# A change to a kernel

A Trainium2 kernel in raw Bass. Each change is traced through the code before it is run; then its result is given, and at the end why.

## The inputs

From the reference program:

~~~python
kernel_name = 'mk_decoder_preln_d1_seqx_r2_cf2df2'
~~~

The reference program's inputs, by name, type and shape:

~~~text
x: float32 [8, 100, 512]
ctx_1024: float32 [8, 722, 512]
L0_attn_wq: float32 [512, 512]
L0_attn_bq: float32 [512]
L0_attn_wk: float32 [512, 512]
L0_attn_bk: float32 [512]
L0_attn_wv: float32 [512, 512]
L0_attn_bv: float32 [512]
L0_attn_wg: float32 [512, 512]
L0_attn_bg: float32 [512]
L0_attn_wo: float32 [512, 512]
L0_attn_bo: float32 [512]
L0_attn_wd: float32 [16, 512]
L0_attn_bd: float32 [16]
L0_attn_gamma: float32 [512]
L0_attn_beta: float32 [512]
L0_xattn_Wq: float32 [512, 512]
L0_xattn_bq: float32 [512]
L0_xattn_Wk: float32 [512, 512]
L0_xattn_bk: float32 [512]
L0_xattn_Wv: float32 [512, 512]
L0_xattn_bv: float32 [512]
L0_xattn_Wo: float32 [512, 512]
L0_xattn_bo: float32 [512]
L0_ffn_W_base: float32 [512, 512]
L0_ffn_b_base: float32 [512]
L0_ffn_W_enc: float32 [8, 512, 128]
L0_ffn_b_enc: float32 [8, 128]
L0_ffn_W_dec: float32 [8, 128, 512]
L0_ffn_b_dec: float32 [8, 512]
L0_ffn_W_down: float32 [8, 512, 64]
L0_ffn_b_down: float32 [8, 64]
L0_ffn_W_up: float32 [8, 64, 512]
L0_ffn_b_up: float32 [8, 512]
L0_ffn_connected_idx: int32 [8]
~~~

## The kernel

This version passes the check below. Parts that the changes do not touch are left out, as marked.

~~~python
from contextlib import ExitStack
import numpy as np
import concourse.bass as bass
from concourse import mybir
F32 = mybir.dt.float32
F16 = mybir.dt.float16
I32 = mybir.dt.int32
ALU = mybir.AluOpType
ACT = mybir.ActivationFunctionType
AX = mybir.AxisListType
B, T, E = 8, 100, 512
H, HD = 16, 32
S = 722
P = 128
C = E // P
HPC = P // HD
# ... lines 17 to 22 left out
SP_ = KT * P
# ... lines 24 to 33 left out
KPLANES = (0, 1, 0)
# ... lines 35 to 38 left out
class Chain:
    def __init__(self, eng, sem, per):
        self.eng, self.sem, self.per, self.item, self.n = eng, sem, per, 0, 0
    def start(self, item):
        self.item, self.n = item, 0
    def step(self, ins):
        self.n += 1
        assert self.n <= self.per
        ins.then_inc(self.sem, 1)
# ... lines 48 to 61 stand in the diff
        sem = lambda name: ctx.enter_context(nc.semaphore("a_" + name))
        ps = ctx.enter_context(nc.psum_tensor("a_ps", [P, 8, 512], F32))
        NST = 3
        stage = sb("stage", [P, NST, C, E], F32)
        x = sb("x", [T, B, E], F32)
        wa = {w: sb(w, [P, 2, C, E], F16) for w in WEIGHTS_A}
        wsplit = {**wa, **keep.wb}
# ... lines 69 to 129 left out
        QK = [(w, oc, hf) for w in range(2) for oc in range(C) for hf in range(2)]
# ... lines 131 to 156 left out
        def _(pool):
# ... lines 158 to 162 left out
            pool.memset(vbuf[:, :, :, HD:HD + 1], WS).then_inc(s_init, 1)
            pool.memset(ones[:, :], 1.0).then_inc(s_init, 1)
            pool.wait_ge(s_const, 16 * 8)
            for u in range(NQ):
# ... lines 167 to 169 left out
                pool.tensor_tensor(qcos[:, u % 2].rearrange("p (b t) -> p b t", t=T),
                                   qraw[:, u % 2].rearrange("p (b t) -> p b t", t=T),
                                   cos[:, None, :].broadcast_to((P, HALF, T)), ALU.mult).then_inc(s_cs, 1)
# ... lines 173 to 180 left out
        def _(act):
# ... lines 182 to 194 left out
            def raw(u):
                w, oc, hf = QK[u]
# ... lines 197 to 200 left out
                act.activation(qraw[:, u % 2], ps[:, 2 + u % 2, 0:NT], ACT.Identity,
                               bias=keep.cols[:, w * C + oc:w * C + oc + 1]).then_inc(s_raw, 1)
# ... lines 203 to 240 left out
        def _(dve):
            chain = Chain(dve, s_rs, 1 + RSQRT_STEPS)
            def weight_lo(i):
                dve.wait_ge(s_whi, i + 1)
                w = wsplit[ALLW[i]]
                dve.scalar_tensor_tensor(out=w[:, 1], in0=stage[:, i % NST], scalar=WS, in1=w[:, 0],
                                         op0=ALU.mult, op1=ALU.subtract).then_inc(s_wlo, 1)
# ... lines 248 to 258 left out
            for b in range(B):
                if b >= 2:
                    dve.wait_ge(s_tp, b - 1)
                dve.tensor_scalar(ntok[:, b % 2], x[:, b], mv[:, b, 0:1], rstd[:, b:b + 1],
                                  ALU.subtract, ALU.mult).then_inc(s_ntok, 1)
# ... lines 264 to 269 left out
            dve.tensor_scalar(keep.cols[:, :], keep.cols[:, :], WS, None, ALU.mult).then_inc(s_dv, 1)
            def rotate(u):
# ... lines 272 to 275 left out
                dve.tensor_tensor(v, v, sin[:, None, :].broadcast_to((P, HALF, T)), ALU.mult).then_inc(s_sn, 1)
# ... lines 277 to 280 left out
                dve.tensor_tensor(qrot[:, u % 2], qsw[:, u % 2], qcos[:, u % 2], ALU.add).then_inc(s_rot, 1)
            def vg(b):
                dve.wait_ge(s_vhi, b + 1)
                dve.tensor_tensor(vbuf[:, b % 2, :, HD + 1:VW], ps[0:T, 4 + b % 2, :].rearrange("t (h w) -> t h w", w=HD),
                                  vbuf[:, b % 2, :, 0:HD], ALU.subtract).then_inc(s_vlo, 1)
# ... lines 286 to 288 left out
                dve.scalar_tensor_tensor(out=gpre[:, b % 2], in0=ps[0:T, 6 + b % 2, :], scalar=1.0 / WS,
                                         in1=bgr[0:T], op0=ALU.mult, op1=ALU.add).then_inc(s_gpre, 1)
            def gate(b):
# ... lines 292 to 294 left out
                dve.scalar_tensor_tensor(out=gout[:, b % 2], in0=gth[:, b % 2], scalar=1.0, in1=gpre[:, b % 2],
                                         op0=ALU.add, op1=ALU.mult).then_inc(s_gout, 1)
# ... lines 297 to 303 left out
            dve.tensor_scalar(dec[:, 0], ps[0:H, 0, 0:B], 1.0 / T, bd[:, 0:1], ALU.mult, ALU.add).then_inc(s_dv, 1)
            dve.wait_ge(s_da, 1)
            dve.tensor_scalar(dec[:, 1], dec[:, 1], 1.0, None, ALU.add).then_inc(s_dv, 1)
# ... lines 307 to 309 left out
            dve.tensor_scalar(dec[:, 0], dec[:, 3], -1.0 / 32.0, 1.0, ALU.mult, ALU.add).then_inc(s_dv, 1)
            dve.wait_ge(s_da, 3)
            dve.tensor_scalar(dec[:, 2], dec[:, 1], 1.0 / SC, None, ALU.mult).then_inc(s_dv, 1)
            dve.wait_ge(s_dv, 6)
            dve.tensor_tensor(decx[:, :, :], keep.ident[0:H, None, 0:H].broadcast_to((H, B, H)),
                              dec[:, 2, :, None].broadcast_to((H, B, H)), ALU.mult).then_inc(s_dv, 1)
# ... lines 316 to 318 left out
        def _(pe):
            pe.wait_ge(s_const, 16 * 8)
            for b in range(B):
# ... lines 322 to 324 left out
                for c in range(C):
                    mm = pe.transpose(ps[:, b % 2, c * T:(c + 1) * T], ntok[:, b % 2, c * P:(c + 1) * P],
                                      keep.ident[0:T, 0:T])
                mm.then_inc(s_tp, 1)
            pe.wait_ge(s_init, 3)
            def qk(u):
                w, oc, hf = QK[u]
# ... lines 332 to 352 left out
            for c in range(C):
                mm = pe.matmul(ps[0:H, 0, 0:B], wdT[:, c, :], nmean[:, c, :], start=(c == 0), stop=(c == C - 1))
            mm.then_inc(s_dp, 1)
# ... lines 356 to 359 left out
def passes(pe, out, stationary, moving, chunks=C, start=True, stop=True):
    steps = [(c, a, b) for c in range(chunks) for a, b in PASSES]
    for i, (c, a, b) in enumerate(steps):
        mm = pe.matmul(out, stationary(a, c), moving(b, c), start=(start and i == 0),
                       stop=(stop and i == len(steps) - 1))
    return mm
class Names:
# ... lines 367 to 415 stand in the diff
    for task in tasks:
        if task[0] in kinds:
            at[task] = n
            n += each.get(task[0], 1)
    return at, n
class Iteration:
    def __init__(self, b, par, cross=True, nxt=True, nxt2=True, tail=True):
        self.b, self.par = b, par
        self.tasks = schedule(cross, nxt, nxt2, tail)
# ... lines 425 to 430 stand in the diff
LAST = [Iteration(6, 0, nxt2=False), Iteration(7, 1, nxt=False, nxt2=False),
        Iteration(8, 0, cross=False, nxt=False, nxt2=False)]
def before(it):
    last = [i for i in FIRST + LAST if isinstance(it.b, int) and i.b == it.b - 1]
    return list((last[0] if last else FULL).pj)
def pj_base(it):
    if isinstance(it.b, int):
        return sum(i.pj_n for i in FIRST if i.b < it.b) + FULL.pj_n * max(0, min(it.b - LOOP_FROM, LOOP_TO - LOOP_FROM)) \
            + sum(i.pj_n for i in LAST if i.b < it.b)
    return it.b * FULL.pj_n + (sum(i.pj_n for i in FIRST) - LOOP_FROM * FULL.pj_n)
def run(eng, body):
    for it in FIRST:
# ... lines 443 to 446 left out
    for it in LAST:
        body(it)
def phase_b(nc, d, keep):
    assert FULL.pj_n % 2 == 0 and FULL.st_n % 3 == 0 and all(i.pj_n % 2 == 0 for i in FIRST + LAST)
    with ExitStack() as ctx:
        sb = lambda name, shape, dt: ctx.enter_context(nc.sbuf_tensor("b_" + name, shape, dt))
        sem = lambda name: ctx.enter_context(nc.semaphore("b_" + name))
        ps = ctx.enter_context(nc.psum_tensor("b_ps", [P, 8, 512], F32))
        PJ, ST, MX, PV = 0, 2, 5, 7
# ... lines 456 to 462 left out
        kring = sb("kring", [P, 2, 2, S], F16)
        kst = sb("kst", [P, H, SP_], F16)
        v2 = sb("v2", [P, 2, KT, H, VW], F16)
        qst = sb("qst", [P, 2, H, P], F16)
# ... lines 467 to 480 left out
        sph = sb("sph", [T, 2, GROUP, P], F16)
        spl = sb("spl", [T, 2, GROUP, P], F16)
        sraw = sb("sraw", [T, H, VW], F32)
        og = sb("og", [T, H, HD], F32)
        tmp = sb("tmp", [T, H, HD], F32)
        small = sb("small", [T, 6, H], F32)
        bn = sb("bn", [T, 6], F32)
        mv = sb("mv", [T, 2], F32)
        ln = sb("ln", [T, 3], F32)
        turned = sb("turned", [P, 2, C, P], F16)
        q2 = sb("q2", [P, 2, C, T], F16)
        o2 = sb("o2", [T, H, HD], F32)
        rec2 = sb("rec2", [T, H], F32)
        oturned = sb("oturned", [P, 2, C, P], F16)
        x2 = sb("x2", [T, E], F32)
        s_const, s_init, s_initd = sem("rows_in"), sem("init"), sem("init_dve")
        s_cst = [sem(f"context_in{i}") for i in range(2)]
# ... lines 498 to 504 stand in the diff
        st_ready, st_free = sem("scores_ready"), sem("scores_used")
        s_p32, s_pl = sem("probs"), sem("probs_lo")
        pv_done, pv_free = sem("output_done"), sem("output_bank_free")
        s_tch, s_thi, s_tlo = sem("tail_chain"), sem("tail_hi"), sem("tail_lo")
        s_x1b = sem("x1_with_bias")
        s_x2, s_x2out = sem("x2"), sem("x2_stored")
        s_self = [sem(n) for n in ("self_q_in", "self_k_in", "self_v_in", "self_gate_in", "self_x_in")]
        s_bias, s_smax, s_ssub, s_sexp = sem("self_biased"), sem("self_max"), sem("self_shifted"), sem("self_probs")
        s_shi, s_slo, s_sout = sem("self_probs_hi"), sem("self_probs_lo"), sem("self_output")
        s_nch, s_mch = sem("self_norm_chain"), sem("self_group_norm_chain")
        s_scaled, s_affine, s_gated = sem("self_scaled"), sem("self_affine"), sem("self_gated")
        s_gam = sem("self_times_gamma")
        s_xb = sem("x_with_bias")
        s_ghi, s_glo = sem("self_turned_hi"), sem("self_turned_lo")
        s_x1, s_lch, s_n2 = sem("x1"), sem("ln2_chain"), sem("ln2")
        s_nhi, s_nlo, s_q2hi, s_q2lo = sem("ln2_turned_hi"), sem("ln2_turned_lo"), sem("query_hi"), sem("query_lo")
        NORM_STEPS, GROUP_STEPS, LN_STEPS, TAIL_STEPS = 5, 5 + RSQRT_STEPS, 3 + RSQRT_STEPS, 4
        block = ctx.enter_context(nc.Block())
# ... lines 523 to 534 stand in the diff
                sp.dma_start(rows[name][:, :], d["rows"][r:r + 1, :].broadcast_to((T, E))).then_inc(s_const, 16)
            sp.wait_ge(s_init, 1)
            def context(m, piece):
# ... lines 538 to 568 stand in the diff
                        sp.wait_ge(s_q2lo, C * it.n + C)
                        for g in range(3):
# ... lines 571 to 579 stand in the diff
        def _(pool):
            pool.memset(kst[:, :, :].bitcast(F32), 0.0).then_inc(s_init, 1)
            pool.wait_ge(s_init, 1)
            pool.memset(kst[96:97, :, 0:S], MS).then_inc(s_init, 1)
            pool.wait_ge(s_init, 2)
            pool.memset(qst[:, :, :, :].bitcast(F32), 0.0).then_inc(s_init, 1)
            pool.memset(v2[:, :, :, :, HD:HD + 1], WS).then_inc(s_init, 1)
            pool.wait_ge(s_const, 16 * 6)
            def split(m, piece, par):
                c, hf = piece // 2, piece % 2
                dst = ch[:, par, :, c, hf * SH:(hf + 1) * SH]
                pool.wait_ge(s_chi, NCX * m + piece + 1)
                pool.tensor_tensor(dst[:, 1], cst[:, hf], dst[:, 0], ALU.subtract).then_inc(s_clo, 1)
            for piece in range(NCX):
                split(0, piece, 0)
            def body(it):
                st_base, n = FULL.st_n * it.b, it.n
                for task, arg in it.tasks:
                    if task == "c":
                        split(it.b + 2, arg, it.par)
                    elif task == "S":
                        for t in range(2):
                            pool.wait_ge(st_free, st_base + it.st[("S", arg)] + t + 1)
                            half = slice(t * KT // 2, (t + 1) * KT // 2)
                            pool.tensor_tensor(pl[:, arg % 2, half, 0:T], p32[:, (2 * arg + t) % 3],
                                               ph[:, arg % 2, half, 0:T], ALU.subtract).then_inc(s_pl, 1)
# ... lines 606 to 612 stand in the diff
                        pool.wait_ge(s_gam, n + 1)
                        pool.tensor_tensor(flat, flat, rows["beta"][:, :], ALU.add).then_inc(s_affine, 1)
                    elif task == "nturn":
                        pool.wait_ge(s_n2, n + 1)
                        pool.tensor_tensor(x1[:, it.npar], x1[:, it.npar], rows["xbo"][:, :], ALU.add).then_inc(s_x1b, 1)
            run(pool, body)
        @block.scalar
        def _(act):
            act.wait_ge(s_init, 4)
            act.wait_ge(s_initd, 5)
            def context_hi(m, piece, par):
                c, hf = piece // 2, piece % 2
                act.wait_ge(s_cst[hf], 16 * (C * m + c + 1))
                act.activation(ch[:, par, 0, c, hf * SH:(hf + 1) * SH], cst[:, hf], ACT.Copy).then_inc(s_chi, 1)
            for piece in range(NCX):
                context_hi(0, piece, 0)
            def body(it):
                base, st_base, b, n = pj_base(it), FULL.st_n * it.b, it.b, it.n
                for task, arg in it.tasks:
                    if task == "c":
                        if arg == 0:
                            after(act, s_vlo, NVU * n)
                            after(act, s_klo, NKU * n)
                        context_hi(b + 2, arg, it.par)
                        continue
                    bank = PJ + it.pj.get((task, arg), 0) % 2
                    ready = base + it.pj.get((task, arg), 0) + 1
                    if task == "k":
                        oc, hf = arg // 2, arg % 2
# ... lines 642 to 650 stand in the diff
                        act.wait_ge(pj_ready, ready)
                        if arg == 0:
                            after(act, pv_done, H * b)
                        m = P if arg < KT - 1 else LASTK
                        act.activation(v2[0:m, it.npar, arg, :, 0:HD], ps[0:m, bank, :].rearrange("p (h w) -> p h w", w=HD),
                                       ACT.Copy).then_inc(s_vhi, 1)
                    elif task == "W":
                        act.wait_ge(st_ready, st_base + it.st[(task, arg)] + 1)
                        act.activation(qst[96:97, it.par, GROUP * arg:GROUP * (arg + 1), 0:T],
                                       ps[96:97, ST + it.st[(task, arg)] % 3, 0:GROUP * T].rearrange("p (h t) -> p h t", t=T),
                                       ACT.Copy).then_inc(st_free, 1)
                    elif task == "S":
                        for t in range(2):
                            use = it.st[(task, arg)] + t
                            src = ps[:, ST + use % 3, 0:KT // 2 * T].rearrange("p (k t) -> p k t", t=T)
                            act.wait_ge(st_ready, st_base + use + 1)
                            after(act, s_pl, 2 * H * b + 2 * arg + t - 2)
                            act.activation(p32[:, (2 * arg + t) % 3], src, ACT.Exp, scale=SC).then_inc(s_p32, 1)
                            if t == 0:
# ... lines 670 to 677 stand in the diff
                    elif task == "strans":
                        act.wait_ge(pj_ready, ready)
                        if arg >= 2 or not isinstance(n, int) or n > 0:
                            act.wait_ge(s_sout, NG * n + arg - 1)
                        act.activation(sph[:, arg % 2, :, 0:T], ps[0:T, bank, 0:GROUP * T].rearrange("p (h t) -> p h t", t=T),
                                       ACT.Copy).then_inc(s_shi, 1)
                    elif task in ("sturn", "nturn", "ttrans"):
                        dst, s = {"sturn": (turned, s_ghi), "nturn": (turned, s_nhi), "ttrans": (oturned, s_thi)}[task]
                        act.wait_ge(pj_ready, ready)
                        act.activation(dst[:, 0, :, 0:T], ps[:, bank, 0:C * T].rearrange("p (c t) -> p c t", t=T),
                                       ACT.Copy).then_inc(s, 1)
                    elif task == "nproj":
                        act.wait_ge(pj_ready, ready)
                        after(act, s_qst, 16 * QST_DMAS * n)
                        for oc in range(C):
                            act.activation(q2[:, 0, oc], ps[:, bank, oc * T:(oc + 1) * T], ACT.Identity,
                                           bias=cols[:, 2 * C + oc:2 * C + oc + 1]).then_inc(s_q2hi, 1)
            run(act, body)
        @block.vector
        def _(dve):
            dve.memset(wrow[:, :, :].bitcast(F32), 0.0).then_inc(s_initd, 1)
            dve.memset(mean_w[:, :], 1.0 / (T * HD)).then_inc(s_initd, 1)
# ... lines 700 to 711 left out
            norm, group = Chain(dve, s_nch, NORM_STEPS), Chain(dve, s_mch, GROUP_STEPS)
            lnorm, tail = Chain(dve, s_lch, LN_STEPS), Chain(dve, s_tch, TAIL_STEPS)
            ogf = og[:, :, :].rearrange("t h w -> t (h w)")
            spread = lambda v: v[:, :, None].broadcast_to((T, H, HD))
            def softmax_out(chain, raw, rec, out, bias):
# ... lines 717 to 719 left out
                chain.step(dve.tensor_tensor(out, out, bias.rearrange("t (h w) -> t h w", w=HD), ALU.add))
            def body(it):
                base, st_base, b, n = pj_base(it), FULL.st_n * it.b, it.b, it.n
                for task, arg in it.tasks:
                    bank = PJ + it.pj.get((task, arg), 0) % 2
                    ready = base + it.pj.get((task, arg), 0) + 1
                    if task == "k":
                        oc, hf = arg // 2, arg % 2
                        cut = slice(hf * SH, (hf + 1) * SH)
                        dve.wait_ge(s_khi, NKU * n + arg + 1)
                        dve.scalar_tensor_tensor(out=kring[:, oc % 2, 1, cut], in0=ps[:, bank, 0:SH],
                                                 scalar=cols[:, 3 * C + oc:3 * C + oc + 1], in1=kring[:, oc % 2, 0, cut],
                                                 op0=ALU.add, op1=ALU.subtract).then_inc(s_klo, 1)
                    elif task == "v":
                        m = P if arg < KT - 1 else LASTK
                        dve.wait_ge(s_vhi, NVU * n + arg + 1)
                        dve.tensor_tensor(v2[0:m, it.npar, arg, :, HD + 1:VW], ps[0:m, bank, :].rearrange("p (h w) -> p h w", w=HD),
                                          v2[0:m, it.npar, arg, :, 0:HD], ALU.subtract).then_inc(s_vlo, 1)
# ... lines 738 to 744 stand in the diff
                        if arg >= 1:
                            dve.wait_ge(st_ready, st_base + it.st[(task, arg - 1)] + 1)
                        else:
                            after(dve, st_ready, st_base)
                        dve.tensor_scalar(wrow[:, :, 96], mx[:, GROUP * arg:GROUP * (arg + 1)], -1.0 / MS, None,
                                          ALU.mult).then_inc(w_ready, 1)
                    elif task == "O":
                        if arg % GROUP == GROUP - 1:
                            g = arg // GROUP
                            dve.wait_ge(pv_done, H * b + arg + 1)
                            if g == 0:
                                after(dve, s_tch, TAIL_STEPS * (b - 1))
                            dve.tensor_copy(osb[:, GROUP * g:GROUP * (g + 1)],
                                            ps[0:T, PV, 0:GROUP * VW].rearrange("p (h w) -> p h w", w=VW)).then_inc(pv_free, 1)
                    elif task == "tnorm":
                        dve.wait_ge(pv_free, NG * b)
                        after(dve, s_tlo, b - 1)
                        tail.start(b - 1)
# ... lines 763 to 769 left out
                    elif task == "tproj":
                        dve.wait_ge(pj_ready, ready)
                        dve.wait_ge(s_x1b, b)
                        after(dve, s_x2out, 16 * (b - 1))
                        dve.scalar_tensor_tensor(out=x2[:, :], in0=ps[0:T, bank, :], scalar=1.0 / WS,
                                                 in1=x1[:, it.npar], op0=ALU.mult, op1=ALU.add).then_inc(s_x2, 1)
                    elif task == "sscore":
                        dve.wait_ge(pj_ready, ready)
                        if arg == 0:
                            after(dve, s_slo, NG * n)
                        for j in range(GROUP):
                            h = GROUP * arg + j
                            ins = dve.scalar_tensor_tensor(out=sc[:, h], in0=keep.pd[:, :], scalar=keep.ld[:, bass.ds(n * H + h, 1)],
                                                           in1=ps[0:T, bank, j * T:(j + 1) * T], op0=ALU.mult, op1=ALU.add)
                        ins.then_inc(s_bias, 1)
                    elif task == "ssoft":
                        dve.wait_ge(s_bias, NG * (n + 1))
# ... lines 787 to 790 left out
                    elif task == "strans":
                        dve.wait_ge(s_shi, NG * n + arg + 1)
                        dve.tensor_tensor(spl[:, arg % 2, :, 0:T], ps[0:T, bank, 0:GROUP * T].rearrange("p (h t) -> p h t", t=T),
                                          sph[:, arg % 2, :, 0:T], ALU.subtract).then_inc(s_slo, 1)
                    elif task == "sout":
                        dve.wait_ge(pj_ready, ready)
                        dve.tensor_copy(sraw[:, GROUP * arg:GROUP * (arg + 1)],
                                        ps[0:T, bank, 0:GROUP * VW].rearrange("p (h w) -> p h w", w=VW)).then_inc(s_sout, 1)
                    elif task == "snorm":
                        dve.wait_ge(s_sout, NG * (n + 1))
                        norm.start(n)
                        softmax_out(norm, sraw, small[:, 0], og[:, :, :], rows["bv"][:, :])
                        norm.step(dve.tensor_reduce(small[:, 1], og[:, :, :], AX.X, ALU.add))
                    elif task == "smean":
                        group.start(n)
                        dve.wait_ge(pj_ready, ready)
                        group.step(dve.tensor_copy(small[:, 2], ps[0:T, bank, 0:H]))
                        group.step(dve.tensor_tensor(og[:, :, :], og[:, :, :], spread(small[:, 2]), ALU.subtract))
                        group.step(dve.tensor_tensor(tmp[:, :, :], og[:, :, :], og[:, :, :], ALU.mult))
                        group.step(dve.tensor_reduce(small[:, 3], tmp[:, :, :], AX.X, ALU.add))
# ... lines 811 to 818 stand in the diff
                        dve.scalar_tensor_tensor(out=ogf, in0=ogf, scalar=0.5, in1=gate[:, :], op0=ALU.mult,
                                                 op1=ALU.mult).then_inc(s_gated, 1)
                    elif task == "sproj":
                        dve.wait_ge(pj_ready, ready)
                        dve.wait_ge(s_xb, n + 1)
                        after(dve, s_x2, n - 1)
                        dve.scalar_tensor_tensor(out=x1[:, it.npar], in0=ps[0:T, bank, :], scalar=1.0 / WS,
                                                 in1=xr[:, :], op0=ALU.mult, op1=ALU.add).then_inc(s_x1, 1)
                        dve.wait_ge(s_x1, n + 1)
                        lnorm.start(n)
                        lnorm.step(dve.bn_stats(bn[:, :], x1[:, it.npar]))
# ... lines 830 to 836 stand in the diff
                        for oc in range(C):
                            dve.wait_ge(s_q2hi, C * n + C)
                            ins = dve.scalar_tensor_tensor(out=q2[:, 1, oc], in0=ps[:, bank, oc * T:(oc + 1) * T],
                                                           scalar=cols[:, 2 * C + oc:2 * C + oc + 1], in1=q2[:, 0, oc],
                                                           op0=ALU.add, op1=ALU.subtract).then_inc(s_q2lo, 1)
            run(dve, body)
        def last_read(it, use):
            order = list(it.pj)
            b, n = it.b, it.n
            if use < 0:
                if isinstance(b, int) and b == FIRST[0].b:
                    return s_init, 0
                order, b, n = before(it), b - 1, n - 1
            task, arg = order[use]
            return {"k": (s_klo, NKU * n + arg + 1), "v": (s_vlo, NVU * n + arg + 1), "sscore": (s_bias, NG * n + arg + 1),
                    "strans": (s_slo, NG * n + arg + 1), "sout": (s_sout, NG * n + arg + 1),
                    "smean": (s_mch, GROUP_STEPS * n + 1), "svar": (s_mch, GROUP_STEPS * n + 5),
                    "sturn": (s_glo, n + 1), "sproj": (s_x1, n + 1), "nturn": (s_nlo, n + 1), "nproj": (s_q2lo, C * n + C),
                    "ttrans": (s_tlo, b), "tproj": (s_x2, b)}[task]
        @block.tensor
        def _(pe):
            pe.wait_ge(s_init, 4)
            pe.wait_ge(s_initd, 5)
            def body(it):
                base, st_base, b, n = pj_base(it), FULL.st_n * it.b, it.b, it.n
                for task, arg in it.tasks:
                    use = it.pj.get((task, arg))
                    if use is not None:
                        bank = PJ + use % 2
                        s, value = last_read(it, use - 2)
                        after(pe, s, value)
                    if task == "k":
                        oc, hf = arg // 2, arg % 2
                        pe.wait_ge(s_clo, NCX * (n + 1))
                        passes(pe, ps[:, bank, 0:SH], lambda p, c: wb["xWk"][:, p, c, oc * P:(oc + 1) * P],
                               lambda p, c: ch[:, it.npar, p, c, hf * SH:(hf + 1) * SH]).then_inc(pj_ready, 1)
                    elif task == "v":
                        m = P if arg < KT - 1 else LASTK
                        pe.wait_ge(s_clo, NCX * (n + 1))
                        passes(pe, ps[0:m, bank, :], lambda p, c: ch[:, it.npar, p, c, arg * P:arg * P + m],
                               lambda p, c: wb["xWv"][:, p, c, :]).then_inc(pj_ready, 1)
# ... lines 878 to 885 stand in the diff
                                           kst[0:96, arg, hf * SH:(hf + 1) * SH], start=True, stop=True)
                        mm.then_inc(mx_ready, 1)
                    elif task == "W":
                        pe.wait_ge(w_ready, NG * b + arg + 1)
                        u = it.st[(task, arg)]
                        after(pe, st_free, st_base + u - 2)
                        for j in range(GROUP):
                            mm = pe.matmul(ps[:, ST + u % 3, j * T:(j + 1) * T], wrow[:, j, :], ident16[:, :],
                                           start=True, stop=True)
                        mm.then_inc(st_ready, 1)
                    elif task == "S":
                        pe.wait_ge(st_free, st_base + it.st[("W", arg // GROUP)] + 1)
                        for t in range(2):
                            u = it.st[(task, arg)] + t
# ... lines 900 to 907 stand in the diff
                            pe.wait_ge(s_vlo, NVU * (b + 1))
                        if arg % GROUP == 0:
                            after(pe, pv_free, NG * b + arg // GROUP)
                        pe.wait_ge(s_pl, 2 * H * b + 2 * arg + 2)
                        out = ps[:, PV, (arg % GROUP) * VW:(arg % GROUP + 1) * VW]
                        for kt in range(KT):
                            m = P if kt < KT - 1 else LASTK
                            hi = lambda last: pe.matmul(out, ph[0:m, arg % 2, kt, :], v2[0:m, it.par, kt, arg, :],
                                                        start=(kt == 0), stop=last)
                            lo = lambda: pe.matmul(out[:, 0:HD + 1], pl[0:m, arg % 2, kt, :],
                                                   v2[0:m, it.par, kt, arg, 0:HD + 1], start=False, stop=False)
                            if kt < KT - 1:
                                hi(False)
                                lo()
                            else:
                                lo()
                                mm = hi(True)
                        mm.then_inc(pv_done, 1)
                    elif task == "sscore":
# ... lines 927 to 929 left out
                        for j in range(GROUP):
                            h = GROUP * arg + j
                            mm = pe.matmul(ps[:, bank, j * T:(j + 1) * T], q1[0:96, h, :], k1[0:96, h, 0:T],
                                           start=True, stop=True)
                        mm.then_inc(pj_ready, 1)
                    elif task == "strans":
                        pe.wait_ge(s_sexp, n + 1)
                        for j in range(GROUP):
                            mm = pe.transpose(ps[0:T, bank, j * T:(j + 1) * T], sc[:, GROUP * arg + j, :], ident[0:T, 0:T])
                        mm.then_inc(pj_ready, 1)
                    elif task == "sout":
                        pe.wait_ge(s_slo, NG * n + arg + 1)
                        pe.wait_ge(s_self[2], 16 * (n + 1))
                        for j in range(GROUP):
# ... lines 944 to 946 left out
                            mm = pe.matmul(out[:, 0:HD + 1], spl[:, arg % 2, j, :], v1[:, h, 0:HD + 1], start=False, stop=True)
                        mm.then_inc(pj_ready, 1)
                    elif task == "smean":
                        pe.wait_ge(s_nch, NORM_STEPS * (n + 1))
                        pe.matmul(ps[:, bank, 0:H], mean_w[:, :], small[:, 1], start=True, stop=True).then_inc(pj_ready, 1)
                    elif task == "svar":
                        pe.wait_ge(s_mch, GROUP_STEPS * n + 4)
                        pe.matmul(ps[:, bank, 0:H], mean_w[:, :], small[:, 3], start=True, stop=True).then_inc(pj_ready, 1)
                    elif task in ("sturn", "nturn", "ttrans"):
# ... lines 956 to 958 left out
                        for c in range(C):
                            mm = pe.transpose(ps[:, bank, c * T:(c + 1) * T], flat[:, c * P:(c + 1) * P], ident[0:T, 0:T])
                        mm.then_inc(pj_ready, 1)
                    elif task in ("sproj", "tproj"):
                        src, w, s, k = {"sproj": (turned, "wo", s_glo, n + 1), "tproj": (oturned, "xWo", s_tlo, b)}[task]
                        pe.wait_ge(s, k)
                        passes(pe, ps[:, bank, :], lambda p, c: src[:, p, c, :], lambda p, c: wb[w][:, p, c, :]).then_inc(pj_ready, 1)
                    elif task == "nproj":
                        pe.wait_ge(s_nlo, n + 1)
                        for oc in range(C):
                            mm = passes(pe, ps[:, bank, oc * T:(oc + 1) * T], lambda p, c: wb["xWq"][:, p, c, oc * P:(oc + 1) * P],
                                        lambda p, c: turned[:, p, c, 0:T])
                        mm.then_inc(pj_ready, 1)
# ... lines 972 to 974 left out
def phase_c(nc, d, keep):
    with ExitStack() as ctx:
        sb = lambda name, shape, dt: ctx.enter_context(nc.sbuf_tensor("c_" + name, shape, dt))
        sem = lambda name: ctx.enter_context(nc.semaphore("c_" + name))
        ps = ctx.enter_context(nc.psum_tensor("c_ps", [P, 8, 512], F32))
# ... lines 980 to 1071 left out
        def _(pool):
# ... lines 1073 to 1081 left out
            def square_sums(u):
                for k in range(C - 1):
# ... lines 1084 to 1088 left out
                    pool.tensor_tensor(sqs[:, u % 2], sqs[:, u % 2] if k else sq[:, 0], sq[:, k + 1],
                                       ALU.add).then_inc(s_sum, 1)
# ... lines 1091 to 1096 left out
        def _(act):
# ... lines 1098 to 1121 left out
            def squares(u):
                for oc in range(C):
# ... lines 1124 to 1127 left out
                    act.activation(sq[:, oc], err[:, i % 2], ACT.Square, scale=1.0 / WS).then_inc(s_sq, 1)
# ... lines 1129 to 1145 left out
        def _(dve):
            chain = Chain(dve, s_rs, 1 + RSQRT_STEPS)
            def weight_lo(i):
                dve.wait_ge(s_whi, i + 1)
                dve.scalar_tensor_tensor(out=LOADS[i][1][:, 1], in0=staged(i), scalar=WS, in1=LOADS[i][1][:, 0],
                                         op0=ALU.mult, op1=ALU.subtract).then_inc(s_wlo, 1)
# ... lines 1152 to 1161 left out
            dve.tensor_scalar(b_enc[:, :], keep.cols[:, 4 * C:4 * C + NA], 1.0 / WS, None, ALU.mult).then_inc(s_b, 1)
# ... lines 1163 to 1166 left out
            for b in range(B):
                if b >= 2:
                    dve.wait_ge(s_tp, b - 1)
                dve.tensor_scalar(ntok[:, b % 2], x[:, b], mv[:, b, 0:1], ve[:, 1, b:b + 1], ALU.subtract,
                                  ALU.mult).then_inc(s_ntok, 1)
# ... lines 1172 to 1182 left out
            def losses(u):
                n, hf = UNITS[u]
                dve.wait_ge(s_sum, (C - 1) * (u + 1))
                dve.tensor_reduce(loss[:, n, hf * HALF:(hf + 1) * HALF], sqs[:, u % 2].rearrange("p (b t) -> p b t", t=T),
                                  AX.X, ALU.add).then_inc(s_loss, 1)
# ... lines 1188 to 1224 left out
            def finish(b):
# ... lines 1226 to 1229 left out
                dve.scalar_tensor_tensor(out=res[:, b % 2], in0=ps[0:T, BA + b % 2, :], scalar=1.0 / WS, in1=x[:, b],
                                         op0=ALU.mult, op1=ALU.add).then_inc(s_res, 1)
            for b in range(B):
                dve.tensor_tensor(x[:, b], x[:, b], bbase[:, :], ALU.add).then_inc(s_b, 1)
                dve.wait_ge(s_adhi, 2 * b + 2)
                dve.scalar_tensor_tensor(out=wdn[:, b % 2, 1], in0=wd32[:, b % 2], scalar=WS, in1=wdn[:, b % 2, 0],
                                         op0=ALU.mult, op1=ALU.subtract).then_inc(s_adlo, 1)
                dve.scalar_tensor_tensor(out=wup[:, b % 2, 1], in0=wu32[:, b % 2], scalar=WS, in1=wup[:, b % 2, 0],
                                         op0=ALU.mult, op1=ALU.subtract).then_inc(s_adlo, 1)
                dve.wait_ge(s_b, b + 2)
                dve.tensor_tensor(x[:, b], x[:, b], bup[:, b % 2], ALU.add).then_inc(s_pre, 1)
# ... lines 1241 to 1246 left out
        def _(pe):
            for b in range(B):
# ... lines 1249 to 1251 left out
                for c in range(C):
                    mm = pe.transpose(ps[:, b % 2, c * T:(c + 1) * T], ntok[:, b % 2, c * P:(c + 1) * P], keep.ident[0:T, 0:T])
                mm.then_inc(s_tp, 1)
# ... lines 1255 to 1340 left out
def build(nc, ins, scr, out, phases="abc"):
    d = {**ins, **scr, "out": out}
    d["w"] = {name[2:]: ap for name, ap in ins.items() if name[:2] == "w_"}
    with ExitStack() as ctx:
# ... lines 1345 to 1350 left out
        with ExitStack() as inner:
            keep.wb = {w: inner.enter_context(nc.sbuf_tensor("k_" + w, [P, 2, C, E], F16)) for w in WEIGHTS_B}
# ... lines 1353 to 1358 left out
def kernel(**inputs):
# ... lines 1360 to 1363 left out
    ins = {k[3:]: nc.dram_tensor(k, v.shape, mybir.dt.from_np(v.dtype), kind="ExternalInput").ap()
# ... lines 1365 to 1369 left out
~~~

## The check

Each version is built for the chip and then run in the instruction-level simulator with its race detector on. The run must end, and the outputs must be finite and agree with the reference within bounds. A version can fail by a data race, a semaphore race, a deadlock, NaN or inf, wrong values, a read of memory that it has not written, or a refusal by the build. The simulator fills memory that was never written with NaN and refuses most reads of bytes that still belong to an earlier tile.

## Change 1, to the kernel above

~~~diff
--- before.py
+++ after.py
@@ -48,14 +48,18 @@
         self.eng.wait_ge(self.sem, self.item * self.per + self.n)
 NEWTON = 3
 RSQRT_STEPS = 2 + 4 * NEWTON
-def rsqrt(dve, chain, y, t, v):
+def rsqrt_guess(dve, chain, y, t, v):
     chain.step(dve.tensor_single_scalar(t.bitcast(I32), v.bitcast(I32), 1, ALU.logical_shift_right))
     chain.step(dve.tensor_scalar(y.bitcast(I32), t.bitcast(I32), -1.0, float(MAGIC), ALU.mult, ALU.add))
+def newton(dve, chain, y, t, v):
+    chain.step(dve.tensor_tensor(t, y, y, ALU.mult))
+    chain.step(dve.tensor_tensor(t, t, v, ALU.mult))
+    chain.step(dve.tensor_scalar(t, t, -0.5, 1.5, ALU.mult, ALU.add))
+    chain.step(dve.tensor_tensor(y, y, t, ALU.mult))
+def rsqrt(dve, chain, y, t, v):
+    rsqrt_guess(dve, chain, y, t, v)
     for _ in range(NEWTON):
-        chain.step(dve.tensor_tensor(t, y, y, ALU.mult))
-        chain.step(dve.tensor_tensor(t, t, v, ALU.mult))
-        chain.step(dve.tensor_scalar(t, t, -0.5, 1.5, ALU.mult, ALU.add))
-        chain.step(dve.tensor_tensor(y, y, t, ALU.mult))
+        newton(dve, chain, y, t, v)
 def phase_a(nc, d, keep):
     with ExitStack() as ctx:
         sb = lambda name, shape, dt: ctx.enter_context(nc.sbuf_tensor("a_" + name, shape, dt))
@@ -367,49 +371,52 @@
     pass
 STEPS = [
     [("tnorm", 0), ("v", 0), ("sscore", 0)],
-    [("v", 1), ("sscore", 1), ("c", 0)],
-    [("k", 0), ("sscore", 2), ("ttrans", 0)],
-    [("k", 1), ("sscore", 3), ("ssoft", 0), ("tproj", 0), ("c", 1)],
-    [("k", 2)],
-    [("k", 3), ("strans", 0), ("strans", 1), ("c", 2)],
-    [("v", 2), ("sout", 0), ("strans", 2)],
-    [("v", 3), ("sout", 1), ("strans", 3), ("c", 3)],
-    [("sout", 2), ("sout", 3), ("snorm", 0)],
-    [("k", 4), ("c", 4)],
-    [("smean", 0), ("k", 5)],
-    [("v", 4), ("c", 5)],
-    [("svar", 0), ("k", 6)],
-    [("k", 7), ("c", 6)],
-    [("v", 5), ("sgate", 0)],
-    [("c", 7)],
-    [("sturn", 0)],
+    [("v", 1), ("sscore", 1)],
+    [("k", 0), ("sscore", 2), ("ttrans", 0), ("c", 0)],
+    [("k", 1), ("sscore", 3), ("ssoft", 0), ("c", 1)],
+    [("k", 2), ("tproj", 0)],
+    [("k", 3), ("c", 2)],
+    [("strans", 0), ("v", 2), ("strans", 1)],
+    [("sout", 0), ("strans", 2), ("c", 3)],
+    [("sout", 1), ("strans", 3)],
+    [("sout", 2), ("sout", 3), ("snorm", 0), ("c", 4)],
+    [("v", 3)],
+    [("smean", 0), ("c", 5)],
+    [("svar", 0), ("v", 4)],
+    [("newton", 0), ("c", 6)],
+    [("newton", 1)],
+    [("newton", 2)],
+    [("sgate", 0), ("k", 4), ("c", 7)],
+    [("sturn", 0), ("k", 5)],
     [("sproj", 0)],
-    [],
-    [("nturn", 0)],
+    [("newton1", 0), ("k", 6)],
+    [("newton1", 1), ("k", 7)],
+    [("v", 5), ("newton1", 2), ("nturn", 0)],
     [("nproj", 0)],
 ]
-LAG_S, LAG_O = 4, 5
+LAG_S, LAG_O = 5, 7
 GROUP = HPC
 NG = H // GROUP
 PJ_TASKS = ("k", "v", "sscore", "strans", "sout", "smean", "svar", "sturn", "sproj", "nturn", "nproj",
             "ttrans", "tproj")
 NKU, NVU, NCX = 2 * C, KT, 2 * C
 KST_DMAS, QST_DMAS, QK1_DMAS = 3 * HPC, 3 * HPC, 3
+PAIR_ENDS = (NKU // 2 - 1, NKU - 1)
 def schedule(cross, nxt, nxt2, tail):
     out = []
     for s, extra in enumerate(STEPS):
-        for task, arg in extra:
-            if (tail if task[0] == "t" else nxt2 if task == "c" else nxt):
-                out.append((task, arg))
+        extra = [(task, arg) for task, arg in extra if (tail if task[0] == "t" else nxt2 if task == "c" else nxt)]
+        if cross and s < H:
+            out.append(("M", s))
+        out += extra[:1]
         if cross:
-            if s < H:
-                out.append(("M", s))
-                if s % GROUP == GROUP - 1:
-                    out.append(("W", s // GROUP))
+            if s % GROUP == 0 and 0 < s <= H:
+                out.append(("W", s // GROUP - 1))
+            if 0 <= s - LAG_O < H:
+                out.append(("O", s - LAG_O))
             if 0 <= s - LAG_S < H:
                 out.append(("S", s - LAG_S))
-            if 0 <= s - LAG_O < H:
-                out.append(("O", s - LAG_O))
+        out += extra[1:]
     return out
 def places(tasks, kinds, each):
     at, n = {}, 0
@@ -425,6 +432,9 @@
         self.n, self.npar = b + 1, (par + 1) % 2
         self.pj, self.pj_n = places(self.tasks, PJ_TASKS, {})
         self.st, self.st_n = places(self.tasks, ("W", "S"), {"S": 2})
+    def reused(self, task, by):
+        again = [t for t, use in self.pj.items() if use == self.pj[task] + 2]
+        return bool(again) and self.tasks.index(again[0]) < self.tasks.index(by)
 FULL = Iteration(1, 1)
 FIRST = [Iteration(-1, 1, cross=False, tail=False), Iteration(0, 0, tail=False), Iteration(1, 1)]
 LOOP_FROM, LOOP_TO = 2, 6
@@ -498,7 +508,7 @@
         s_chi, s_clo = sem("context_hi"), sem("context_lo")
         pj_ready = sem("projection_ready")
         s_khi, s_klo = sem("keys_hi"), sem("keys_lo")
-        s_kst = [sem(f"key_stack_in{c}") for c in range(C)]
+        s_kst = [sem(f"key_stack_in{pair}") for pair in range(2)]
         s_vhi, s_vlo = sem("values_hi"), sem("values_lo")
         s_qst = sem("query_stack_in")
         mx_ready, mx_done, w_ready = sem("max_scores"), sem("maxima"), sem("maxima_spread")
@@ -523,12 +533,6 @@
         def after(eng, s, value, least=1):
             if not isinstance(value, int) or value >= least:
                 eng.wait_ge(s, value)
-        def key_stack(queue, it, c):
-            queue.wait_ge(s_klo, NKU * it.n + 2 * c + 2)
-            for g in range(3):
-                for r in range(HPC):
-                    queue.dma_start(kst[HD * g:HD * (g + 1), HPC * c + r, 0:S],
-                                    kring[HD * r:HD * (r + 1), c % 2, KPLANES[g], :]).then_inc(s_kst[c], 16)
         @block.sync
         def _(sp):
             for name, r in (("gamma", 1), ("beta", 2), ("bo", 3), ("bv", 4), ("xbv", 5), ("xbo", 6)):
@@ -538,31 +542,44 @@
                 c, hf = piece // 2, piece % 2
                 after(sp, s_clo, NCX * m + piece - 1)
                 sp.dma_start(cst[:, hf], d["ctx"][m, c, :, hf * SH:(hf + 1) * SH]).then_inc(s_cst[hf], 16)
-            def self_inputs(n):
-                after(sp, pj_ready, self_inputs.scored)
+            def key_stack(pair):
+                for g in range(3):
+                    for r in range(HPC):
+                        sp.dma_start(kst[HD * g:HD * (g + 1), 2 * HPC * pair + r:2 * HPC * (pair + 1):HPC, 0:S],
+                                     kring[HD * r:HD * (r + 1), :, KPLANES[g], :]).then_inc(s_kst[pair], 16)
+            def self_stacks(n):
                 for g in range(3):
                     for stack, src, planes, s in ((q1, d["q1"], QPLANES, s_self[0]), (k1, d["k1"], KPLANES, s_self[1])):
                         sp.dma_start(stack[HD * g:HD * (g + 1), :, 0:T],
                                      src[planes[g], :, bass.ds(n * T, T)].rearrange("(h w) t -> w h t", w=HD)).then_inc(s, 16)
-                after(sp, s_sout, NG * n)
+            def self_values(n):
                 sp.dma_start(v1[:, :, :], d["v1"][n].rearrange("t (h w) -> t h w", w=VW)).then_inc(s_self[2], 16)
-                after(sp, s_gated, n)
+            def self_gate(n):
                 sp.dma_start(gate[:, :], d["gate"][n]).then_inc(s_self[3], 16)
-                after(sp, s_x1, n)
+            def self_x(n):
                 sp.dma_start(xr[:, :], d["x"][n]).then_inc(s_self[4], 16)
+            self_stacks(0)
+            self_values(0)
+            self_gate(0)
+            self_x(0)
             for piece in range(NCX):
                 context(0, piece)
             def body(it):
                 for task, arg in it.tasks:
-                    if task == "sscore" and arg == 0:
-                        if isinstance(it.b, int) and it.b == -1:
-                            self_inputs.scored = 0
-                            self_inputs(0)
-                    elif task == "c":
-                        context(it.b + 2, arg)
-                    elif task == "k" and arg % 2 and it.b is not None and ("S", 0) not in it.st:
-                        key_stack(sp, it, arg // 2)
-                    elif task == "tproj":
+                    if task == "c":
+                        if arg + 1 < NCX:
+                            context(it.b + 2, arg + 1)
+                    elif (task, arg) == ("v", 0) and ("c", 0) in it.tasks:
+                        context(it.b + 2, 0)
+                    elif task == "k" and arg in PAIR_ENDS and ("S", 0) not in it.st:
+                        sp.wait_ge(s_klo, NKU * it.n + arg + 1)
+                        key_stack(PAIR_ENDS.index(arg))
+                    elif task == "O" and (arg + 1) % (H // 2) == 0 and ("k", 0) in it.pj:
+                        pair = arg // (H // 2)
+                        assert it.reused(("k", PAIR_ENDS[pair]), (task, arg))
+                        sp.wait_ge(pv_done, H * it.b + arg + 1)
+                        key_stack(pair)
+                    elif ("tproj", 0) in it.pj and (task, arg) == (("S", 0) if ("S", 0) in it.st else ("tproj", 0)):
                         sp.wait_ge(s_x2, it.b)
                         sp.dma_start(d["x2"][it.b - 1], x2[:, :]).then_inc(s_x2out, 16)
                     elif task == "nproj":
@@ -571,9 +588,20 @@
                             for r in range(HPC):
                                 sp.dma_start(qst[HD * g:HD * (g + 1), it.npar, r:H:HPC, 0:T],
                                              q2[HD * r:HD * (r + 1), QPLANES[g], :, :]).then_inc(s_qst, 16)
-                        if ("c", 0) in it.tasks:
-                            self_inputs.scored = pj_base(it) + it.pj[("sscore", NG - 1)] + 1
-                            self_inputs(it.b + 2)
+                    elif ("c", 0) not in it.tasks:
+                        continue
+                    elif task == "snorm":
+                        sp.wait_ge(pj_ready, pj_base(it) + it.pj[("sscore", NG - 1)] + 1)
+                        self_stacks(it.n + 1)
+                    elif task == "svar":
+                        sp.wait_ge(s_sout, NG * (it.n + 1))
+                        self_values(it.n + 1)
+                    elif task == "sturn":
+                        sp.wait_ge(s_gated, it.n + 1)
+                        self_gate(it.n + 1)
+                    elif task == "nturn":
+                        sp.wait_ge(s_x1, it.n + 1)
+                        self_x(it.n + 1)
             run(sp, body)
             sp.wait_ge(s_x2out, 16 * B)
         @block.gpsimd
@@ -606,7 +634,7 @@
                     elif task == "ssoft":
                         pool.wait_ge(s_self[4], 16 * (n + 1))
                         pool.tensor_tensor(xr[:, :], xr[:, :], rows["bo"][:, :], ALU.add).then_inc(s_xb, 1)
-                    elif task == "svar":
+                    elif (task, arg) == ("newton", NEWTON - 1):
                         pool.wait_ge(s_scaled, n + 1)
                         flat = og[:, :, :].rearrange("t h w -> t (h w)")
                         pool.tensor_tensor(flat, flat, rows["gamma"][:, :], ALU.mult).then_inc(s_gam, 1)
@@ -642,9 +670,9 @@
                         act.wait_ge(pj_ready, ready)
                         if hf == 0:
                             if oc >= 2:
-                                act.wait_ge(s_kst[oc - 2], 16 * KST_DMAS * (n + 1))
+                                act.wait_ge(s_kst[0], 16 * KST_DMAS * (n + 1))
                             else:
-                                after(act, s_kst[oc + 2], 16 * KST_DMAS * n)
+                                after(act, s_kst[1], 16 * KST_DMAS * n)
                         act.activation(kring[:, oc % 2, 0, hf * SH:(hf + 1) * SH], ps[:, bank, 0:SH], ACT.Identity,
                                        bias=cols[:, 3 * C + oc:3 * C + oc + 1]).then_inc(s_khi, 1)
                     elif task == "v":
@@ -670,8 +698,6 @@
                                 after(act, pv_done, H * b + arg - 1)
                             act.activation(ph[:, arg % 2, t * KT // 2:(t + 1) * KT // 2, 0:T], src, ACT.Exp,
                                            scale=SC).then_inc(st_free, 1)
-                        if arg % GROUP == GROUP - 1 and ("k", 0) in it.pj:
-                            key_stack(act, it, arg // GROUP)
                     elif task == "ssoft":
                         act.wait_ge(s_ssub, n + 1)
                         act.activation(sc[:, :, :], sc[:, :, :], ACT.Exp, scale=SC).then_inc(s_sexp, 1)
@@ -738,7 +764,7 @@
                     elif task == "M":
                         dve.wait_ge(mx_ready, H * b + arg + 1)
                         if arg % GROUP == 0:
-                            after(dve, w_ready, NG * b + arg // GROUP)
+                            after(dve, w_ready, NG * (b - 1) + arg // GROUP + 1)
                         dve.tensor_reduce(mx[:, arg:arg + 1], ps[0:T, MX:MX + 2, 0:SH], AX.XY, ALU.max).then_inc(mx_done, 1)
                     elif task == "W":
                         dve.wait_ge(mx_done, H * b + GROUP * (arg + 1))
@@ -811,8 +837,11 @@
                     elif task == "svar":
                         dve.wait_ge(pj_ready, ready)
                         group.step(dve.tensor_scalar(small[:, 2], ps[0:T, bank, 0:H], EPS, None, ALU.add))
-                        rsqrt(dve, group, small[:, 4], small[:, 5], small[:, 2])
-                        dve.tensor_tensor(og[:, :, :], og[:, :, :], spread(small[:, 4]), ALU.mult).then_inc(s_scaled, 1)
+                        rsqrt_guess(dve, group, small[:, 4], small[:, 5], small[:, 2])
+                    elif task == "newton":
+                        newton(dve, group, small[:, 4], small[:, 5], small[:, 2])
+                        if arg == NEWTON - 1:
+                            dve.tensor_tensor(og[:, :, :], og[:, :, :], spread(small[:, 4]), ALU.mult).then_inc(s_scaled, 1)
                     elif task == "sgate":
                         dve.wait_ge(s_affine, n + 1)
                         dve.wait_ge(s_self[3], 16 * (n + 1))
@@ -830,7 +859,11 @@
                         dve.memset(ln[:, 2:3], 0.0)
                         lnorm.step(dve.bn_aggr(mv[:, :], bn[:, :]))
                         lnorm.step(dve.tensor_scalar(ln[:, 0:1], mv[:, 1:2], EPS, None, ALU.add))
-                        rsqrt(dve, lnorm, ln[:, 1:2], ln[:, 2:3], ln[:, 0:1])
+                        rsqrt_guess(dve, lnorm, ln[:, 1:2], ln[:, 2:3], ln[:, 0:1])
+                    elif task == "newton1":
+                        newton(dve, lnorm, ln[:, 1:2], ln[:, 2:3], ln[:, 0:1])
+                        if arg < NEWTON - 1:
+                            continue
                         dve.tensor_scalar(ogf, x1[:, it.npar], mv[:, 0:1], ln[:, 1:2], ALU.subtract,
                                           ALU.mult).then_inc(s_n2, 1)
                     elif task == "nproj":
@@ -878,8 +911,8 @@
                     elif task == "M":
                         if arg == 0:
                             pe.wait_ge(s_qst, 16 * QST_DMAS * (b + 1))
-                        if arg % HPC == 0:
-                            pe.wait_ge(s_kst[arg // HPC], 16 * KST_DMAS * (b + 1))
+                        if arg % (H // 2) == 0:
+                            pe.wait_ge(s_kst[arg // (H // 2)], 16 * KST_DMAS * (b + 1))
                         after(pe, mx_done, H * b + arg)
                         for hf in range(2):
                             mm = pe.matmul(ps[:, MX + hf, 0:SH], qst[0:96, it.par, arg, :],
@@ -900,8 +933,8 @@
                             after(pe, st_free, st_base + u - 2)
                             for k in range(KT // 2):
                                 kt = t * KT // 2 + k
-                                mm = pe.matmul(ps[:, ST + u % 3, k * T:(k + 1) * T], kst[0:97, arg, kt * P:(kt + 1) * P],
-                                               qst[0:97, it.par, arg, 0:T], start=True, stop=True)
+                                mm = pe.matmul(ps[:, ST + u % 3, k * T:(k + 1) * T], kst[:, arg, kt * P:(kt + 1) * P],
+                                               qst[:, it.par, arg, 0:T], start=True, stop=True)
                             mm.then_inc(st_ready, 1)
                     elif task == "O":
                         if arg == 0:
~~~

### Trace

1. The diff, in order.
- `rsqrt` is split into `rsqrt_guess` and `newton`; the arithmetic is the same.
- `STEPS` is rewritten with 23 rows (0 to 22). `LAG_S` is 5 and `LAG_O` is 7. Each step now emits M, first extra, W, O, S, other extras.
- `reused` is new. `s_kst` shrinks from four semaphores to two.
- `key_stack` moves wholly to SP, one head pair group (8 heads) at a time.
- Self inputs become four functions, called up front and at snorm, svar, sturn and nturn. Context DMAs are issued one piece earlier.
- Pool does gamma/beta at `("newton", 2)`. ACT's kring waits use the pair semaphores.
- DVE's `mx` wait changes, and Newton steps become tasks of their own.
- PE's M waits use pairs. S reads 128 rows of `kst`/`qst` instead of 97.

2. Chain counts. `GROUP_STEPS` = 5 + 14 = 19: copy, subtract, square, reduce (4), eps (5), guess (7), three Newtons (19). `last_read` for svar is 19n+5, the eps add, which is the last PSUM read. `LN_STEPS` = 17: stats, aggr, eps, guess (5), Newtons (17). Chain state lives in the object, and `self.eng.wait_ge(self.sem, self.item * self.per + self.n)` stands after each step, so splitting over tasks keeps each read-after-write ordered. Between svar (step 12) and newton 2 (step 15) the printed DVE tasks other than the Newton ones write no `small` row 2, 4 or 5. `ln` and `mv` are likewise untouched by tasks other than newton1 between sproj (18) and newton1 2 (21).

3. PSUM projection banks. Uses per FULL: k 8, v 6, sscore/strans/sout 12, smean, svar, sturn, sproj, nturn, nproj 6, ttrans and tproj 2, which is 34. Without the tail it is 32; for b=7 and b=8 it is 2. All are even, so the assert holds. Bank order follows `it.pj`, built from the same list, and `last_read(it, use - 2)` looks up the new order. At an iteration's start `before(it)` supplies the previous one's order.

4. Can the new order deadlock over W and `mx`? Step 4 gives M4, k2, W0. The old M4 wait would have been on W0 itself. The new value is `NG * (b - 1) + arg // GROUP + 1`: for b=0 it is -3 to 0, skipped; for b=1 M0 needs w_ready 1, which is W0 of b=0. Each M column group therefore waits for its own previous reader. W's wait `mx_done >= H*b + 4*(arg+1)` is met by M0..M3. W3 comes at step 16 and S12 at step 17, so S's wait on W's `st_free` points backwards.

5. ph, pl and p32. S(a) is at step a+5, and O(a-2) also at step a+5, emitted just before S. ACT's S(a) waits pv_done H*b+a-1, which is O(a-2): earlier on PE. O(a-2) needs `s_pl` of S(a-2), two steps back. For a=2: step 7 is M7, sout0, O0, S2. The last, O15, is at step 22. `st_n` = 4 + 32 = 36, divisible by 3. No circle.

6. kst overwrite. SP on O7 waits pv_done H*b+8. PE completes matmuls in program order according to the Trainium skill's TensorE page, so M0..M7 and S0..S7 of this b, the readers of heads 0..7, are finished. O15 covers heads 8..15 in the same way. Is `kring` complete by then, with no s_klo wait? k3 at step 5 is followed in `pj` by strans0 and v2; v2 reuses its bank and PE waits s_klo 8n+4 there, before O7 (step 14). After k7 (step 20) come v5 and nturn; nturn waits s_klo 8n+8 before O15. `assert it.reused(...)` checks this, and holds. In iteration -1 SP waits `s_klo` directly at k3 and k7.

7. kst DMA shapes and counts. Destination heads 8*pair+r and 8*pair+r+4, [32, 2, 722]; source `kring[..., :, plane, :]` is [32, 2, 722]. Slot i holds oc = 2*pair+i, head 4*oc+r: matching. 3*4 = 12 DMAs, 192 per round, and all waits use 16*KST_DMAS. k4 and k6 wait `s_kst[0]` >= 192(n+1), issued at O7, before step 16. k0 and k2 wait `s_kst[1]` >= 192n, issued at the previous O15 or at k7. M0 and M8 wait 192(b+1). Iteration 7 has no k, so no stray stack.

8. Context. `("v",0)` issues piece 0 with s_clo >= 8m-1; c0..c6 issue pieces 1..7 with s_clo >= 8m+arg. Each cst half is freed by piece-2, and that split comes earlier in task order. All eight pieces are issued once.

9. Self inputs in steady state. q1/k1 for n+1 wait until sscore 3 is complete on PE. v1 waits s_sout 4(n+1). Gate waits s_gated n+1, with sgate at 16 before sturn at 17. xr waits s_x1 n+1. Iteration 6 has no c, so n=8 is never loaded. Iteration 5 loads n=7.

10. First self inputs. They now stand right after `sp.wait_ge(s_init, 1)`, where formerly eight context DMAs came first; their s_clo waits followed ACT's `wait_ge(s_initd, 5)`. Does that lost order matter? The DMA writes `q1[..., 0:T]`, while PE reads `q1[0:96, h, :]`, so any columns past T need a filler. Pool's printed memsets are kst, qst and v2 only. A DVE filler would be in the lines left out. If it clears the whole of q1 it races with the DMA; if it clears only columns past T it does not. The deciding lines are not printed, so this remains an open risk with no printed conflict. The initial v1, gate and xr loads meet no printed writer.

11. S with 128 rows. `kst` is zeroed whole, then row 96 columns 0:S set to MS; `qst` is zeroed whole. PE waits `s_init` 4. Rows 97..127 are therefore 0*0: written, finite, and adding nothing. ACT's row 96 write is ordered by S's `st_free` wait.

12. x2 store. It moves to S0 (step 5), after tproj (step 4), or to tproj itself for b=8. SP waits `s_x2` b, and DVE's next x2 write waits `s_x2out` 16(b-1). Both hold.

13. Pool and DVE hand-over. s_scaled is raised in newton 2 (step 15); Pool runs gamma and beta at that task; sgate at 16 waits s_affine. newton1 2 precedes nturn inside row 21, so Pool's s_n2 wait and PE's nturn look backwards. ogf is overwritten only after DVE has waited for sproj, which follows PE's sturn transposes.

14. strans/sout: strans2 follows sout0 in row 7 and strans3 follows sout1 in row 8, as ACT's `s_sout` NG*n+arg-1 requires. smean at 11 follows snorm at 9.

15. Weighing. Every printed wait points to an earlier task and every reuse traced has an order. The riskiest new access is the SP write of kst without an s_klo wait; pv_done together with the `reused` assert closes it. The unclosed doubt is q1's initial fill, which would be a data race. The forecast is a pass.

Verdict before the run: it passes the check (chance of passing: 66 in 100).

### Result

The version passed the check.

## Why change 1 passed

A near version deadlocked:

~~~text
DeadlockException: Deadlock detected!
simulate(): machine quiescent with 5 timeline(s) still parked — deadlock:
  The program has branches, so an instruction said to be still to come may never run.
  Core 0: SP is stuck at I-11923 (UnconditionalBranch, just after kernel.py:584): b_x2_stored (Sem168) is 112 and must be >= 128. Everything found on this core that adds to it has run; SP I-1897 (DMACopy, kernel.py:584) is the last in program order.
[cut]
~~~

From that version to this one:

~~~diff
--- before.py
+++ after.py
@@ -580,5 +580,5 @@
                         sp.wait_ge(pv_done, H * it.b + arg + 1)
                         key_stack(pair)
-                    elif (task, arg) == ("S", 0) and ("tproj", 0) in it.pj:
+                    elif ("tproj", 0) in it.pj and (task, arg) == (("S", 0) if ("S", 0) in it.st else ("tproj", 0)):
                         sp.wait_ge(s_x2, it.b)
                         sp.dma_start(d["x2"][it.b - 1], x2[:, :]).then_inc(s_x2out, 16)
~~~

The easiest place to break is SP's x2 store, which this change moves from `task == "tproj"` to a later task. The final wait `sp.wait_ge(s_x2out, 16 * B)` needs 8 stores of 16, which is 128. The tail runs in iterations b = 1 to 8, each storing `d["x2"][it.b - 1]`. The last one is `Iteration(8, 0, cross=False, nxt=False, nxt2=False)`. `schedule` emits `("S", ...)` only under `if cross:`, so b = 8 holds just tnorm, ttrans and tproj.

The near version stored only at `(task, arg) == ("S", 0)`. That fires for b = 1 to 7, giving 7 * 16 = 112. The message reports exactly that: `b_x2_stored` "is 112 and must be >= 128", with every increment found already run. SP then parks for ever after the loop.

This version picks `("S", 0) if ("S", 0) in it.st else ("tproj", 0)`. For b = 8 `it.st` is empty, so the store falls to tproj and the count reaches 128. No earlier branch of the chain takes tproj. Where S0 exists, row 5 follows tproj in row 4, so `sp.wait_ge(s_x2, it.b)` looks backwards.

The rule comes from the code: the final count must equal the stores issued over all iterations, and the message confirms it.

On a chip. No chip run of this version is shown, and a pass in the simulator leaves that open.

The trace in hindsight. The forecast was right. Step 12 decided the point the near version broke: it placed the store at S0 "or to tproj itself for b=8". It checked `s_x2` and DVE's `16(b-1)` wait, but did not total the eight stores against `sp.wait_ge(s_x2out, 16 * B)`. Step 10 rested on left-out lines about the first fill of `q1`; the run reported no race there, which settles that doubt for the simulator only. Step 15 ranked the `kst` write as riskiest; steps 6 and 7 close it with `pv_done` and the `reused` assert.

To carry over. When a DMA is re-hung on a different task of a schedule that drops tasks in its first or last iterations, list the iterations that still contain the new task and compare the total of increments with the final wait.
